# Layer norm, offset-sampled attention, and shared plus top-two routed experts

A Trainium2 kernel in raw Bass, and a series of changes to it. Each change is traced through the code, then its result is given.

The kernel takes 8192 tokens as 64 tiles of 128, grouped into 16 blocks of four tiles, and each engine runs its own instruction stream ordered against the others by semaphores. For each block ACT normalises into one of four slots of xs, DVE and Pool split the result into high and low f16 halves in rows16, PE turns them through the PSUM banks of pA and pB, and the turned copies land in xT for the projections. DVE then picks two experts per token and computes row slots and the attention's sampling, while PE, ACT and DVE run the shared experts. Pool scatters the rows into sorted_rows by indirect DMA, SP loads them back in turns of at most eight ahead, and the engines run the routed jobs. Finished blocks of base are written out by SP, after which Pool adds the routed results onto them by indirect DMA.

## The inputs

The reference program's inputs, by name, type and shape:

~~~text
L0_attn_x: float32 [8, 1024, 128]
L0_attn_W_off: float32 [128, 64]
L0_attn_b_off: float32 [64]
L0_attn_W_attn: float32 [128, 32]
L0_attn_b_attn: float32 [32]
L0_attn_W_out: float32 [128, 128]
L0_attn_b_out: float32 [128]
L0_ffn_router_w: float32 [8, 128]
L0_ffn_expert_bias: float32 [8]
L0_ffn_w1: float32 [8, 256, 128]
L0_ffn_w3: float32 [8, 256, 128]
L0_ffn_w2: float32 [8, 128, 256]
L0_ffn_sw1: float32 [2, 256, 128]
L0_ffn_sw3: float32 [2, 256, 128]
L0_ffn_sw2: float32 [2, 128, 256]
~~~

## The kernel

This version passes the check below. Parts that the changes do not touch are left out, as marked.

~~~python
from contextlib import ExitStack
import numpy as np
import concourse.bass as bass
from concourse import mybir
ALU = mybir.AluOpType
ACT = mybir.ActivationFunctionType
AX = mybir.AxisListType
F32 = mybir.dt.float32
F16 = mybir.dt.float16
I32 = mybir.dt.int32
I16 = mybir.dt.int16
U32 = mybir.dt.uint32
P = 128
BATCH, SEQ = 8, 1024
TOK = BATCH * SEQ
NT = TOK // P
BLK = 512
TPB = BLK // P
NB = TOK // BLK
TPS = SEQ // P
HEADS, POINTS = 8, 4
HP = HEADS * POINTS
E, NSH, HID = 8, 2, 256
NE = E + NSH
CHOICES = 2
PROJ = 2 * HP + E
NQ = 8
RING = 4
RUNS = [(0, 1, 8), (1, 7, 8), (1, 2, 7), (2, 6, 8), (2, 3, 6), (3, 5, 8), (3, 4, 5), (4, 5, 8), (5, 7, 8), (5, 6, 7), (6, 7, 8)]
PAIRS = [(u, v) for u, lo, hi in RUNS for v in range(lo, hi)]
NPAIR = len(PAIRS)
NEWS = [set(PAIRS[g]) - set(PAIRS[g - 1]) for g in range(1, NPAIR)]
assert len(set(PAIRS)) == NPAIR == E * (E - 1) // 2 and all(len(n) == 1 for n in NEWS)
COMER = [None] + [min(n) for n in NEWS]
EXTRAS = NPAIR - 1
TILES = NT
MAIN_STEPS = TILES // 2
XTILES = (EXTRAS + 1) // 2
STEPS = MAIN_STEPS + XTILES
SLOTS = TILES * P
ROWW = 137
CW, DEST = 128, 136
UNROLL = 8
FIELD = 3
PER_WORD = 5
HALF = 3
PER_LOAD = 5
WORDS = -(-TILES // PER_WORD)
XS = 4096.0
WS = 64.0
EPS = 1e-5
LO16, HI16 = 16, 8
GRP = 8
NG = HP // GRP
W1, W3, W2 = 0, HID, 2 * HID
WCOL = 3 * HID
UNITS = TOK // BLK * NSH * 2
ROUND = 8
PARTS = [(0, 2), (2, 5), (5, 10), (10, 16)]
PART_OF = [k for k, (lo, hi) in enumerate(PARTS) for _ in range(lo, hi)]
ROOT_AT = {1: 1, 2: 4, 3: 9}
COPY_FROM = 6
CSUM_BLOCK = 8
ATT = 4
APAIRS = NT // 2
GAP_UNIT, SEG_UNIT, TAB_UNIT, TABLE_UNIT, LOGIT_UNIT, SIZE_UNIT = 3, 6, 10, 12, 12, 14
SPREAD_UNIT = UNITS - 4
REG_LOAD = 4
PACE_FROM, PACE = 9, 50
ADDS = 3
AHEAD, OUT_SEMS = 8, 8
EXTRA_FROM = 8
class Job:
    def __init__(self, t=None, i=None):
        self.t, self.i = t, i
        self.main = t is not None
        self.step = t // 2 if self.main else MAIN_STEPS + i
        self.turns = not self.main or t % 2 == 0
        self.experts = 2 if self.main else min(2, EXTRAS - 2 * i)
        self.cols = self.experts * HID
JOBS = ([Job(t=t) for t in range(EXTRA_FROM)] + [Job(i=i) for i in range(XTILES)]
        + [Job(t=t) for t in range(EXTRA_FROM, TILES)])
NJOB = len(JOBS)
TURN_ORDER = [job.step for job in JOBS if job.turns]
for n, step in enumerate(TURN_ORDER):
    for job in JOBS:
        if job.step == step:
            job.turn = n
for q, job in enumerate(JOBS):
    job.place = q
FIRST_OF_TURN = [min(q for q in range(NJOB) if JOBS[q].turn == n) for n in range(STEPS)]
WRITE_AT = [min(n for n in range(AHEAD, STEPS) if FIRST_OF_TURN[n - AHEAD + 1] >= TPB * (i + 1) // ADDS + 3) for i in range(NB)]
LAST_EXTRA = max(job.place for job in JOBS if not job.main)
LAST_OF_TURN = [max(q for q in range(NJOB) if JOBS[q].turn == n) for n in range(STEPS)]
def comes_back(a):
    return max([g for g in range(a) if COMER[a] in PAIRS[g]], default=-1)
def constants():
    p = np.arange(P)
    b_of, h_of = p // GRP, p % GRP
    ah = np.arange(HI16 * GRP)
    a_of, g_of = ah // GRP, ah % GRP
    token = (np.arange(NT)[None, :] // TPB) * BLK + p[:, None] * TPB + np.arange(NT)[None, :] % TPB
    pairs = np.array(PAIRS)
    sides = (pairs[:, :, None] == np.arange(E)[None, None, :]).reshape(NPAIR, 2 * E)
# ... lines 105 to 113 left out
    wide = lambda v: np.broadcast_to(v[None, :], (P, len(v)))
    return {
        "ident": np.eye(P, dtype=f16),
        "before": (p[:, None] < p[None, :]).astype(f16),
        "ones": np.ones((P, P), f16),
        "low_sel": (p[:, None] % LO16 == b_of[None, :]).astype(f16),
        "high_mask": (p[:, None] // LO16 == a_of[None, :]).astype(f16),
        "same_gather": (h_of[:, None] == g_of[None, :]).astype(f16),
        "from_last": wide(E - np.arange(E)).astype(f32),
        "tile_start": (P * p[:, None]).astype(f32),
        "pair_step": np.broadcast_to(pair_step[None], (P, 2 + 2 * E, NPAIR)).astype(f16),
        "away": away,
        "pack": pack,
        "dest": token.astype(np.int32),
        "ones32": np.ones((P, P), f32),
    }
def past(t, k):
    return not isinstance(t, int) or t >= k
def pipeline(eng, total, unroll, peel, parts, begin=lambda g: None):
    last = max(lag for lag, _ in parts)
    full = total // unroll
    for s in range(unroll * peel):
        if s % unroll == 0:
            begin(s // unroll)
        for lag, part in parts:
            if s >= lag:
                part((s - lag) // unroll, (s - lag) % unroll)
    if peel < full:
        with eng.Fori(peel, full) as g:
            begin(g)
            for r in range(unroll):
                for lag, part in parts:
                    part(g + (r - lag) // unroll, (r - lag) % unroll)
    for s in range(unroll * full, total + last):
        if s % unroll == 0:
            begin(s // unroll)
        for lag, part in parts:
            if s - lag < total:
                part((s - lag) // unroll, (s - lag) % unroll)
def straight(lo, hi, parts):
    for s in range(lo, hi):
        for lag, part, first, last in parts:
            if first <= s - lag < last:
                part((s - lag) // ROUND, (s - lag) % ROUND)
def rounds(eng, lo, hi, parts):
    with eng.Fori(lo, hi) as g:
        for u in range(ROUND):
            for lag, part, _, _ in parts:
                part(g + (u - lag) // ROUND, (u - lag) % ROUND)
def layer_kernel(nc, x, wall, wproj, bproj, w_out, b_out, const, out, sorted_rows, y_rows):
    with ExitStack() as ctx:
        def sb(name, shape, dt):
            return ctx.enter_context(nc.sbuf_tensor(name, shape, dt))
        def sem(name):
            return ctx.enter_context(nc.semaphore(name))
        pAB = ctx.enter_context(nc.psum_tensor("pAB", [P, 4, 512], F32))
        pA, pB = pAB[:, 0:2, :], pAB[:, 2:4, :]
        pY = ctx.enter_context(nc.psum_tensor("pY", [P, 2, 512], F32))
        pV = ctx.enter_context(nc.psum_tensor("pV", [P, 2, 512], F32))
# ... lines 173 to 240 left out
        xe = proj[:].bitcast(I32).rearrange("p t c -> p (t c)")[:, 0:EXTRAS * ROWW].rearrange("p (a w) -> p a w", w=ROWW)
        yt = xT[:].bitcast(F32).rearrange("p i s (t c) -> p (i s t) c", c=P)
        spread = hot_row[:, 0:TILES * 2 * E].rearrange("p (t m) -> p t m", m=2 * E)
        sides = early[:, 512:1536].rearrange("p (t k e) -> p t k e", k=2, e=E)
# ... lines 245 to 249 left out
        tsel = small[:].rearrange("p r c -> p (r c)").bitcast(F16).rearrange("p (g c) -> p g c", g=BATCH * 2)
        rows16 = rows[:].bitcast(F16)
        rows32 = rows[:].bitcast(F32)
        xr16 = xr.bitcast(F16)
        xr32 = xr.bitcast(F32)
# ... lines 255 to 260 left out
        first_in = sem("first_in")
        const_in = sem("const_in")
        w_split_hi = sem("w_split_hi")
        w_split = sem("w_split")
        w2_ready = sem("w2_ready")
        wp_hi = sem("wp_hi")
        share_set = sem("share_set")
        small_split = sem("small_split")
        pool_go = sem("pool_go")
        stats_done = sem("stats_done")
        dv = sem("dv")
        var_ready = sem("var_ready")
        root_ready = sem("root_ready")
        scaled = sem("scaled")
        xs_ready = sem("xs_ready")
        rows_hi = sem("rows_hi")
        rows_lo = sem("rows_lo")
        turned = sem("turned")
        xt_ready = sem("xt_ready")
        xt_low = sem("xt_low")
        proj_done = sem("proj_done")
        proj_read = sem("proj_read")
        meta_init = sem("meta_init")
        scratch_free = sem("scratch_free")
        gap_ready = sem("gap_ready")
        choice_ready = sem("choice_ready")
        gap_exp = sem("gap_exp")
        cw_pair = sem("cw_pair")
        cw_part = sem("cw_part")
        cw_ready = sem("cw_ready")
        seg_ready = sem("seg_ready")
        seg_done = sem("seg_done")
# ... lines 293 to 347 left out
        def rows_landed(eng, step):
            n = TURN_ORDER.index(step)
            before = sum(1 if s < MAIN_STEPS else min(2, EXTRAS - 2 * (s - MAIN_STEPS)) for s in TURN_ORDER[n % AHEAD:n + 1:AHEAD])
            eng.wait_ge(d_in[n % AHEAD], 16 * before)
        def rows16_of(job, k):
            return xr16[:, job.step, k] if job.main else xe16[:, 2 * job.i + k]
        block = ctx.enter_context(nc.Block())
        @block.sync
        def _(sp):
            for q in range(NQ):
                sp.dma_start(base_blk[:, NB // NQ * q:NB // NQ * (q + 1), :],
                             x_blk[NB // NQ * q:NB // NQ * (q + 1)].rearrange("i p w -> p i w")).then_inc(x_in[q], 16)
                if q == NQ // 2 - 1:
                    for r in range(2):
                        sp.dma_start(wraw[:, r, 0:W2], wall[r, :, 0:W2]).then_inc(w_in[r], 16)
            for dst, src in [(wo[:], w_out), (bo_raw[:], b_out.broadcast_to([P, P]))] + [(c[k][:], const[k]) for k in const if k != "ident"]:
                sp.dma_start(dst, src).then_inc(const_in, 16)
            for r in range(2):
                sp.dma_start(second[:, :, r, :], wall[r, :, W2:WCOL].rearrange("p (h c) -> p h c", h=2)).then_inc(w2_ready, 16)
            sp.wait_ge(scratch_free, 1)
            for e in range(NSH, NE):
                sp.dma_start(second[:, :, e, :], wall[e, :, W2:WCOL].rearrange("p (h c) -> p h c", h=2)).then_inc(w2_ready, 16)
            with sp.Fori(1, NE // 2) as g:
                for r in range(2):
                    sp.wait_ge(w_split, 2 * g + r - 1)
                    sp.dma_start(wraw[:, r, 0:W2], wall[bass.ds(2 * g + r, 1), :, 0:W2].rearrange("o p w -> p (o w)")
                                 ).then_inc(w_in[r], 16)
            def write_block(i):
                sp.wait_ge(attn_added, i + 1)
                sp.dma_start(out_blk[i], base_blk[:, i, :]).then_inc(out_done, 16)
            def load_extra(a, landed):
                with sp.register(f"extra{a}") as tile:
                    sp.reg_load(tile, segi[0:1, 1, a:a + 1])
                    at = nc.s_assert_within(sp.snap(tile), 0, TILES - 1, skip_runtime_bounds_check_because="clamped")
                    sp.dma_start(xe[:, a - 1], sorted_tiles[bass.ds(at, 1)].rearrange("o p w -> p (o w)")).then_inc(landed, 16)
            sp.wait_ge(sorted_in, 16 * NT)
            for n, step in enumerate(TURN_ORDER):
                if n >= AHEAD:
                    sp.wait_ge(d_turn, n + 1 - AHEAD)
                if step < MAIN_STEPS:
                    sp.dma_start(xr[:, step], sorted_steps[step]).then_inc(d_in[n % AHEAD], 16)
                else:
                    if step == MAIN_STEPS:
                        sp.wait_ge(hot_ready, BATCH)
                        sp.wait_ge(aw_ready, 2 * BATCH)
                        sp.wait_ge(extras_ready, 1)
                    for a in range(2 * (step - MAIN_STEPS) + 1, min(2 * (step - MAIN_STEPS) + 2, EXTRAS) + 1):
                        load_extra(a, d_in[n % AHEAD])
                for i in range(NB):
                    if n == WRITE_AT[i]:
                        write_block(i)
            sp.wait_ge(out_done, 16 * NB)
        @block.tensor
        def _(pe):
            def turn(g, r):
                i = 4 * g + r
                pe.wait_ge(rows_lo, i + 1)
                if past(i, 2):
                    pe.wait_ge(xt_ready, i - 1)
                if i - 2 >= COPY_FROM:
                    pe.wait_ge(xt_low, i - 1 - COPY_FROM)
                for bank, off in ((pA, 0), (pB, P)):
                    for j in range(TPB):
                        mm = pe.matmul(bank[:, r % 2, j * P:(j + 1) * P],
                                       rows16[:, bass.ds(TPB * i + j, 1), off:off + P].rearrange("p o c -> p (o c)"),
                                       c["ident"][:], start=True, stop=True)
                mm.then_inc(turned, 1)
            def project(g, r):
                i = 4 * g + r
                pe.wait_ge(xt_ready, i + 1)
                if i >= COPY_FROM:
                    pe.wait_ge(xt_low, i + 1 - COPY_FROM)
                if past(i, 2):
                    pe.wait_ge(proj_read, i - 1)
                for j in range(TPB):
                    for m, (s, w) in enumerate(((0, 0), (0, 1), (1, 0), (1, 1))):
                        mm = pe.matmul(pV[:, r % 2, j * PROJ:(j + 1) * PROJ],
                                       xT[:, bass.ds(i, 1), s, j * P:(j + 1) * P].rearrange("p o c -> p (o c)"),
                                       wp[:, w, :], start=(m == 0), stop=(m == 3))
                mm.then_inc(proj_done, 1)
                if i == CSUM_BLOCK:
                    pe.wait_ge(const_in, 16 * n_const)
                    pe.matmul(pY[:, 1, 0:P], c["ones32"][:], wo[:], start=True, stop=True).then_inc(csum_done, 1)
            pe.wait_ge(small_split, 1)
            pipeline(pe, NB, 4, 4, [(0, turn), (1, project)])
            def routing_products(g, u):
                n = ROUND * g + u
# ... lines 435 to 516 left out
            FIRST, SECOND = 2, 4
            FIRST_LEAD = SECOND - FIRST + 1
            loaded = []
            def load_experts(t):
                if t % (PER_WORD * PER_LOAD) == 0:
                    at = t // PER_WORD
                    _, now = nc.values_load_multi_w_load_instructions(
                        words[0:1, 0, at:min(at + PER_LOAD, WORDS)], engines=(mybir.EngineType.PE,), min_val=0,
                        max_val=2 ** (2 * FIELD * PER_WORD) - 1,
                        skip_runtime_bounds_check_because="every field is an expert")
                    loaded.extend(now)
            def expert(t, k):
                at = FIELD * (2 * (t % PER_WORD) + k)
                word = loaded[t // PER_WORD]
                return nc.s_assert_within((word >> at if at else word) % 2 ** FIELD, 0, E - 1,
                                          skip_runtime_bounds_check_because="every field is an expert")
            def first_weight(t, k, s, col):
                e = expert(t, k)
                return flat_w[:, (s * NE + NSH) * WCOL + col:][:, bass.ds(e * WCOL, P)]
            def second_weight(t, k, h):
                e = expert(t, k)
                return flat_w2[:, ((h * NE + NSH) * WCOL + W2) // 2:][:, bass.ds(e * (WCOL // 2), P)]
            def ready_expert(t, k):
                if t < TILES:
                    if k == 0:
                        load_experts(t)
                    pe.lower_val(expert(t, k) * WCOL)
            def ready_first(t, k, col):
                if t < TILES:
                    for s in range(2):
                        pe.lower_ap(first_weight(t, k, s, col), for_matmul_weights=True)
            def ready_second(t, k, h):
                if t < TILES:
                    pe.lower_ap(second_weight(t, k, h))
            def spread_sides():
                pe.wait_ge(spread_ready, 1)
                pe.wait_ge(y_read, NB)
                for b in range(2):
                    mm = pe.matmul(pY[:, b, :], c["ones"][:], spread.rearrange("p t m -> p (t m)")[:, b * BLK:(b + 1) * BLK],
                                   start=True, stop=True)
                mm.then_inc(sides_done, 1)
# ... lines 558 to 596 left out
            def r_second(g, r):
# ... lines 598 to 605 left out
                else:
                    pe.wait_ge(y_read, NB)
                for k in range(job.experts):
                    o = pY[:, q % 2, k * P:(k + 1) * P]
                    for h in range(2):
                        c0 = (2 * k + h) * P
                        if job.main:
                            w = second_weight(job.t, k, h)
                        else:
                            w = second[:, h, NSH + COMER[2 * job.i + k + 1], :]
                        mm = pe.matmul(o, hbuf[:, q % 4, c0:c0 + P], w, start=(h == 0), stop=(h == 1))
# ... lines 617 to 621 left out
            load_experts(0)
            pipeline(pe, NJOB, UNROLL, NJOB // UNROLL, [(0, r_turn), (SECOND, r_second), (FIRST, r_first)])
        @block.scalar
        def _(act):
            for dst, src in [(wp_raw[:], wproj), (c["ident"][:], const["ident"]), (bp[:], bproj)]:
                act.dma_start(dst, src).then_inc(first_in, 16)
            def split_high(g, r):
                act.wait_ge(w_in[r], 16 * (g + 1))
                nc.scalar.activation(whi[:, bass.ds(2 * g + r, 1), 0:W2].rearrange("p o c -> p (o c)"),
                                     wraw[:, r, 0:W2], ACT.Copy, scale=WS).then_inc(w_split_hi, 1)
            def root(k):
                part = slice(TPB * PARTS[k][0], TPB * PARTS[k][1])
                act.wait_ge(var_ready, k + 1)
                nc.scalar.activation(st[:, 5, part], st[:, 4, part], ACT.Sqrt).then_inc(root_ready, 1)
            root(0)
            act.wait_ge(first_in, 16 * 3)
            nc.scalar.activation(wp[:, 0, :], wp_raw[:], ACT.Copy, scale=WS).then_inc(wp_hi, 1)
            def normalise(g, r):
                i = 4 * g + r
                act.wait_ge(scaled, PART_OF[i] + 1)
                if i >= 4:
                    act.wait_ge(rows_lo, i - 3)
                for j in range(TPB):
                    t = TPB * i + j
                    a = nc.scalar.activation(xs[:, r, j, :], base[:, t, :], ACT.Identity, bias=st[:, 1, t:t + 1],
                                             scale=st[:, 7, t:t + 1])
                a.then_inc(xs_ready, 1)
            def turned_copy(g, r):
                i = 4 * g + r
                act.wait_ge(turned, i + 1)
                for s, bank in enumerate((pA, pB) if i < COPY_FROM else (pA,)):
                    a = nc.scalar.copy(xT[:, bass.ds(i, 1), s, :].rearrange("p o c -> p (o c)"), bank[:, r % 2, :])
                a.then_inc(xt_ready, 1)
            def later_roots(g, r):
                for k, step in ROOT_AT.items():
                    if 4 * g + r == step:
                        root(k)
            def shared_high(g, r):
                i = 4 * g + r
                if i == CSUM_BLOCK:
                    act.wait_ge(const_in, 16 * n_const)
                    nc.scalar.copy(bo[:], bo_raw[:]).then_inc(wp_hi, 1)
                if i >= NB - NSH:
                    split_high(0, i - (NB - NSH))
            pipeline(act, NB, 4, 4, [(0, normalise), (1, shared_high), (2, turned_copy), (0, later_roots)])
            def exponentials(g, u):
                n = ROUND * g + u
# ... lines 669 to 685 left out
            def silu_unit(b, u):
                n = 8 * b + u
                act.wait_ge(l1, n + 1)
                if past(n, 2):
                    act.wait_ge(hf_done, n - 1)
                nc.scalar.activation(silu[:, u % 2, :], pA[:, u % 2, :], ACT.Silu,
                                     scale=1 / (XS * WS)).then_inc(silu_done, 1)
            def hot_copy(g, u):
                m = ROUND * (g - ATT) + u
                act.wait_ge(hot_turned, m + 1)
                if past(m, 2):
                    act.wait_ge(v_done, m - 1)
                nc.scalar.copy(hotT[:, u % 2, :], pV16[:, 0, :]).then_inc(hotT_ready, 1)
            def routed_high(g, u):
                if u % 4 == 1:
                    split_high(g - (ATT - 1), u // 4)
# ... lines 702 to 710 left out
            def r_xt(g, r):
                job = JOBS[UNROLL * g + r]
                if not job.turns:
                    return
                act.wait_ge(d_turn, job.turn + 1)
                if job.turn == 0:
                    act.wait_ge(v_done, APAIRS)
                if job.turn >= RING:
                    act.wait_ge(d_l1, LAST_OF_TURN[job.turn - RING] + 1)
                n = 2 if job.main else job.experts
                nc.scalar.copy(xrT[:, job.turn % RING, 0:n], pT16[:, job.turn % 2, 0:n]).then_inc(d_xt, 1)
                if job.turn == 0:
                    act.wait_ge(sides_done, 1)
                    nc.scalar.copy(sides.rearrange("p t k e -> p (t k e)"), pY[:].rearrange("p b c -> p (b c)")).then_inc(sides_ready, 1)
            def r_silu(g, r):
                q = UNROLL * g + r
                job = JOBS[q]
                act.wait_ge(d_a, q + 1)
                if q >= 2:
                    act.wait_ge(d_hf, q - 1)
                else:
                    act.wait_ge(hf_done, UNITS)
                    act.wait_ge(l2, UNITS)
                nc.scalar.activation(silu[:, q % 2, 0:job.cols], pAB[:, 2 * (q % 2), 0:job.cols], ACT.Silu,
                                     scale=1 / (XS * WS)).then_inc(d_silu, 1)
            pipeline(act, NJOB, UNROLL, NJOB // UNROLL, [(0, r_xt), (2, r_silu)])
        @block.gpsimd
        def _(pool):
            nc.gpsimd.memset(share[:], 2.0 / P).then_inc(share_set, 1)
            def rows_low(g, r):
                i = 4 * g + r
                pool.wait_ge(rows_hi, i + 1)
                pool.sem_inc(pool_go, 1)
                nc.gpsimd.tensor_tensor(rows16[:, bass.ds(TPB * i, TPB), P:2 * P], xs[:, r, :, :],
                                        rows16[:, bass.ds(TPB * i, TPB), 0:P], ALU.subtract).then_inc(rows_lo, 1)
            pipeline(pool, NB, 4, 1, [(0, rows_low)])
            pool.wait_ge(const_in, 16 * n_const)
            nc.gpsimd.tensor_copy(rows[:, :, DEST], c["dest"][:]).then_inc(meta_init, 1)
            pool.wait_ge(cw_pair, 1)
            for m, (choice, k) in enumerate(((5, 8), (4, 9))):
                nc.gpsimd.tensor_tensor(r8[:, choice], r8[:, choice], rt[:, k, :].unsqueeze(2).broadcast_to([P, NT, E]),
                                        ALU.mult).then_inc(cw_part, 1)
            pool.wait_ge(cw_part, 2)
            nc.gpsimd.tensor_tensor(rows32[:, :, CW:CW + E], r8[:, 5], r8[:, 4], ALU.add).then_inc(cw_ready, 1)
            pool.wait_ge(slot_ready, 1)
            pool.wait_ge(cw_ready, 1)
            pool.wait_ge(meta_init, 1)
            for t in range(NT):
                pool.wait_ge(hf_done, min(PACE_FROM + t * PACE // NT, UNITS))
                pool.indirect_dma_start(sorted_rows, bass.IndirectOffsetOnAxis(ap=slot[:, t:t + 1].bitcast(U32), axis=0),
                                        rows[:, t, :], None, bounds_check=SLOTS - 1).then_inc(sorted_in, 16)
            for i in range(NB):
                pool.wait_ge(l1, 4 * i + 4)
                nc.gpsimd.memset(yt[:, TPB * i:TPB * (i + 1)], 0.0).then_inc(y_cleared, 1)
            def r_send(job):
                t = job.t
                pool.wait_ge(d_y, max(job.place, LAST_EXTRA) + 1)
                if t >= OUT_SEMS:
                    pool.wait_ge(d_out[t % OUT_SEMS], 16 * (t // OUT_SEMS))
                pool.sem_inc(pool_go, 1)
                pool.indirect_dma_start(out_rows, bass.IndirectOffsetOnAxis(ap=xr[:, job.step, t % 2, DEST:DEST + 1].bitcast(U32), axis=0),
                                        yt[:, t], None, bounds_check=TOK - 1, oob_is_err=False,
                                        compute_op=ALU.add).then_inc(d_out[t % OUT_SEMS], 16)
            pool.wait_ge(out_done, 16 * NB)
            for job in JOBS:
                if job.main:
                    r_send(job)
            for t in range(TILES - OUT_SEMS, TILES):
                pool.wait_ge(d_out[t % OUT_SEMS], 16 * (t // OUT_SEMS + 1))
        @block.vector
        def _(dve):
            v = nc.vector
            steps = [0]
            def then(ins):
                steps[0] += 1
                ins.then_inc(dv, 1)
                dve.wait_ge(dv, steps[0])
            def split_low(g, r):
                row = lambda a: a[:, bass.ds(2 * g + r, 1), 0:W2].rearrange("p o c -> p (o c)")
                dve.wait_ge(w_split_hi, 2 * g + r + 1)
                v.scalar_tensor_tensor(row(wlo), wraw[:, r, 0:W2], WS, row(whi), ALU.mult, ALU.subtract).then_inc(w_split, 1)
            def block_statistics(i):
                if i % (NB // NQ) == 0:
                    dve.wait_ge(x_in[i // (NB // NQ)], 16)
                for t in range(TPB * i, TPB * (i + 1)):
                    ins = v.bn_stats(stats[:, t, :], base[:, t, :])
                ins.then_inc(stats_done, 1)
            def variances(k):
# ... lines 799 to 806 left out
                v.tensor_scalar(st[:, 4, part], st[:, 2, part], 1.0 / P / (2 * XS) ** 2, EPS / (2 * XS) ** 2,
                                ALU.mult, ALU.add).then_inc(var_ready, 1)
            def scales(part):
                row = lambda k: st[:, k, TPB * PARTS[part][0]:TPB * PARTS[part][1]]
                dve.wait_ge(root_ready, part + 1)
                then(v.reciprocal(row(6), row(5)))
                then(v.tensor_tensor(row(6), row(6), row(4), ALU.mult))
                then(v.tensor_tensor(row(6), row(6), row(5), ALU.add))
                then(v.reciprocal(row(7), row(6)))
                v.scalar_tensor_tensor(row(1), row(0), -0.5, row(7), ALU.mult, ALU.mult).then_inc(scaled, 1)
            for i in range(*PARTS[0]):
                block_statistics(i)
# ... lines 819 to 825 left out
            variances(1)
            def later_parts(g, r):
                i = 4 * g + r
                if i == 1:
# ... lines 830 to 833 left out
                    scales(3)
                for later in {1: (5,), 2: (6, 7), 3: (8, 9), 5: (10,), 6: (11,), 7: (12, 13), 8: (14,), 9: (15,)}.get(i, ()):
                    block_statistics(later)
                if i == 4:
                    variances(2)
                if i == 9:
                    variances(3)
                if i == CSUM_BLOCK + 3:
                    dve.wait_ge(csum_done, 1)
                    v.tensor_scalar(csum[:], pY[:, 1, 0:P], 1 / XS, None, ALU.mult)
                    dve.wait_ge(wp_hi, 2)
                    v.tensor_tensor(bo[P // 2:P, :], bo_raw[P // 2:P, :], bo[P // 2:P, :], ALU.subtract).then_inc(small_split, 1)
            def turned_low(g, r):
                i = 4 * g + r
                if i >= COPY_FROM:
                    dve.wait_ge(turned, i + 1)
                    v.tensor_copy(xT[:, i, 1, :], pB[:, r % 2, :]).then_inc(xt_low, 1)
            def rows_high(g, r):
                i = 4 * g + r
                dve.wait_ge(xs_ready, i + 1)
                v.tensor_copy(rows16[:, TPB * i:TPB * (i + 1), 0:P], xs[:, r, :, :]).then_inc(rows_hi, 1)
            def read_projections(g, r):
                i = 4 * g + r
                dve.wait_ge(proj_done, i + 1)
                v.scalar_tensor_tensor(proj[:, bass.ds(TPB * i, TPB), :],
                                       pV[:, r % 2, 0:TPB * PROJ].rearrange("p (j c) -> p j c", c=PROJ), 1 / (XS * WS),
                                       bp[:].unsqueeze(1).broadcast_to([P, TPB, PROJ]),
                                       ALU.mult, ALU.add).then_inc(proj_read, 1)
            def shared_low(g, r):
                i = 4 * g + r
                if i >= NB - NSH:
                    split_low(0, i - (NB - NSH))
            pipeline(dve, NB, 4, 4, [(0, later_parts), (0, rows_high), (2, turned_low), (4, read_projections), (2, shared_low)])
            def hf_unit(b, u):
                n = 8 * b + u
                dve.wait_ge(silu_done, n + 1)
                if past(n, 4):
                    dve.wait_ge(l2, n - 3)
                v.scalar_tensor_tensor(hbuf[:, u % 4, :], pB[:, u % 2, :], 1 / (XS * WS), silu[:, u % 2, :],
                                       ALU.mult, ALU.mult).then_inc(hf_done, 1)
            def add_shared(b, u):
                if u % 4 != 3:
                    return
                i = 2 * b + u // 4
                dve.wait_ge(l2, 4 * i + 4)
                row = base_blk[:, bass.ds(i, 1), :].rearrange("p o w -> p (o w)")
                v.scalar_tensor_tensor(row, pY[:, u // 4, :], 1.0, row, ALU.mult, ALU.add).then_inc(y_read, 1)
            shared_parts = [(0, hf_unit, 0, UNITS), (4, add_shared, 0, UNITS)]
            unit = [0]
            def shared_unit():
                straight(unit[0], unit[0] + 1, shared_parts)
                unit[0] += 1
            dve.wait_ge(proj_read, NB)
            logits = proj[:, :, 2 * HP:PROJ]
            wide8 = lambda a: a.unsqueeze(2).broadcast_to([P, NT, E])
            from_last = c["from_last"][:].unsqueeze(1).broadcast_to([P, NT, E])
            def largest(values, eq, score, out_max, out_rank):
                then(v.tensor_reduce(out_max, values, AX.X, ALU.max))
                then(v.tensor_tensor(eq, values, wide8(out_max), ALU.is_equal))
                then(v.tensor_tensor(score, eq, from_last, ALU.mult))
                then(v.tensor_reduce(out_rank, score, AX.X, ALU.max))
            largest(logits, r8[:, 0], r8[:, 1], rt[:, 0, :], rt[:, 1, :])
            shared_unit()
            then(v.tensor_tensor(r8[:, 5], r8[:, 1], wide8(rt[:, 1, :]), ALU.is_equal))
            then(v.scalar_tensor_tensor(r8[:, 3], r8[:, 5], -1e30, logits, ALU.mult, ALU.add))
            shared_unit()
            largest(r8[:, 3], r8[:, 0], r8[:, 1], rt[:, 2, :], rt[:, 3, :])
# ... lines 901 to 915 left out
            v.memset(seg16[:, 0, 0:1], 0.0)
            then(v.tensor_tensor_scan(scan.rearrange("p g t -> p (g t)"), flat, flat, 0.0, ALU.add, ALU.max))
            then(v.tensor_copy(seg16[:, 0, 1:NPAIR], scan[:, 0:NPAIR - 1, NT - 1]))
            v.tensor_tensor(seg16[:, 1, :], scan[:, :, NT - 1], seg16[:, 0, :], ALU.subtract).then_inc(seg_ready, 1)
            shared_unit()
            dve.wait_ge(gap_exp, 1)
            then(v.tensor_scalar(rt[:, 6, :], rt[:, 5, :], 1.0, None, ALU.add))
            then(v.reciprocal(rt[:, 8, :], rt[:, 6, :]))
            v.tensor_tensor(rt[:, 9, :], rt[:, 8, :], rt[:, 5, :], ALU.mult).then_inc(cw_pair, 1)
            shared_unit()
            assert unit[0] >= SEG_UNIT
            dve.wait_ge(seg_done, 1)
            then(v.scalar_tensor_tensor(seg[:, 0, :], pV[:, 0, 0:NPAIR], -1.0, seg16[:, 0, :], ALU.add, ALU.subtract))
            then(v.tensor_tensor(place, scan, seg[:, 0, :].unsqueeze(2).broadcast_to([P, NPAIR, NT]), ALU.add))
            shared_unit()
            then(v.tensor_tensor(place, place, paired, ALU.mult))
            then(v.tensor_reduce(rt[:, 0, :], place.rearrange("p g t -> p t g"), AX.X, ALU.add))
            v.tensor_copy(slot[:], rt[:, 0, :]).then_inc(slot_ready, 1)
            shared_unit()
            then(v.scalar_tensor_tensor(tab_scr, pV[:, 0, 32:32 + NPAIR].unsqueeze(1).broadcast_to([P, 2 + 2 * E, NPAIR]),
                                        c["tile_start"][:], c["pair_step"][:], ALU.is_le, ALU.mult))
            then(v.tensor_reduce(tab_f[:], tab_scr, AX.X, ALU.add))
            v.tensor_copy(tab16[:], tab_f[:, 0:2]).then_inc(tab_ready, 1)
            first_row = xT[:, 0:NB:2, :, 0].unsqueeze(3).broadcast_to([P, BATCH, 2, HI16 * GRP])
            mask = c["high_mask"][:].unsqueeze(1).unsqueeze(1).broadcast_to([P, BATCH, 2, HI16 * GRP])
            dve.wait_ge(xt_ready, NB)
            dve.wait_ge(xt_low, NB - COPY_FROM)
            then(v.tensor_tensor(tsel.rearrange("p (b s) c -> p b s c", s=2), mask, first_row, ALU.mult))
            shared_unit()
            weight4 = weight.rearrange("p t (h k) -> p t h k", k=POINTS)
            wide4 = lambda a: a.unsqueeze(3).broadcast_to([P, NT, HEADS, POINTS])
            then(v.tensor_reduce(wmax[:, 0], weight4, AX.X, ALU.max))
            shared_unit()
            assert unit[0] >= TAB_UNIT
            dve.wait_ge(tab_done, 1)
            part = lambda k, h: pV[0:1, 0, (k + 2) * P + h * WORDS:(k + 2) * P + (h + 1) * WORDS]
            for h in range(2):
                v.tensor_scalar(words[:, h, :], part(1, h), float(2 ** FIELD), None, ALU.mult)
                then(v.tensor_copy(words[:, 2 + h, :], part(0, h)))
# ... lines 955 to 962 left out
            idx3 = idx.rearrange("p (t k) -> p t k", k=HP)
            v.tensor_scalar(offsets, offsets, 127.5, -128.0, ALU.min, ALU.max).then_inc(clipped, 1)
            shared_unit()
            assert unit[0] >= TABLE_UNIT
# ... lines 967 to 974 left out
            dve.wait_ge(logit_exp, 1)
            then(v.tensor_reduce(wmax[:, 1], weight4, AX.X, ALU.add))
            shared_unit()
            then(v.reciprocal(wmax[:, 0], wmax[:, 1]))
# ... lines 979 to 998 left out
            def one_hot(g, u):
                batch = 2 * (g - ATT) + (u // 4 + 1)
                if u % 4 == 0 and past(batch, 2):
                    dve.wait_ge(hot_turned, 4 * batch - 4)
                src = proj_i16[:, bass.ds(TPS * batch, TPS), 0:HP].rearrange("p t (g h) -> p t g h", h=GRP)
                for k in range(LO16 // 4 * (u % 4), LO16 // 4 * (u % 4 + 1)):
                    ins = v.tensor_scalar(hot[:, (u // 4 + 1) % 2, :, :, k, :], src, float(k), None, ALU.is_equal)
                if u % 4 == 3:
                    ins.then_inc(hot_ready, 1)
# ... lines 1008 to 1032 left out
            def keep_sums(g, u):
                if u % 4 == 3:
                    m = ROUND * (g - ATT) + u
                    dve.wait_ge(v_read, m + 1)
                    v.tensor_copy(attn_all[:, bass.ds(ROUND * (2 * (g - ATT) + u // 4), 8)],
                                  attn[:, u // 4, :]).then_inc(attn_saved, 1)
            def routed_low(g, u):
                if u % 4 == 2:
                    split_low(g - (ATT - 1), u // 4)
# ... lines 1042 to 1059 left out
            def spread_out(g, u):
                if ROUND * g + u == SPREAD_UNIT:
                    dve.wait_ge(hot_turned, 4 * (BATCH - 1))
                    v.tensor_tensor(spread, c["ident"][:, 0:TILES].unsqueeze(2).broadcast_to([P, TILES, 2 * E]),
                                    tab_f[:, 2:2 + 2 * E].unsqueeze(1).broadcast_to([P, TILES, 2 * E]),
                                    ALU.mult).then_inc(spread_ready, 1)
            def table_of_extras(g, u):
                if ROUND * g + u == UNITS - 1:
                    extra_table()
# ... lines 1069 to 1086 left out
            def r_hf(g, r):
                q = UNROLL * g + r
                job = JOBS[q]
                dve.wait_ge(d_l1, q + 1)
                dve.wait_ge(d_silu, q + 1)
                if q >= 4:
                    dve.wait_ge(d_l2, q - 3)
                v.scalar_tensor_tensor(hbuf[:, q % 4, 0:job.cols], pAB[:, 2 * (q % 2) + 1, 0:job.cols], 1 / (XS * WS), silu[:, q % 2, 0:job.cols],
                                       ALU.mult, ALU.mult).then_inc(d_hf, 1)
# ... lines 1096 to 1105 left out
            def side_sums(g, r):
                job = JOBS[UNROLL * g + r]
                if job.main and job.turns:
                    dve.wait_ge(side_parts, job.step + 1)
                    v.tensor_reduce(share_w[:, 2 * job.step:2 * job.step + 2], side_scr[:, job.step % 2], AX.X, ALU.add).then_inc(share_ready, 1)
            def extra_shares(g, r):
                job = JOBS[UNROLL * g + r]
                if job.main:
                    return
                rows_landed(dve, job.step)
                for k in range(job.experts):
                    a = 2 * job.i + k + 1
                    v.tensor_tensor(extra_w[:, a:a + 1], xe32[:, a - 1, CW + COMER[a]:CW + COMER[a] + 1], active[:, a:a + 1],
                                    ALU.mult).then_inc(extra_parts, 1)
            def y_first(g, r):
# ... lines 1121 to 1123 left out
                if q == 0:
                    dve.wait_ge(y_cleared, NB)
                if job.main:
                    dve.wait_ge(share_ready, job.step + 1)
                    if q == LAST_EXTRA + 1:
                        dve.wait_ge(d_y, q)
                    v.scalar_tensor_tensor(yt[:, job.t], pY[:, q % 2, 0:P], share_w[:, job.t, 0:1], yt[:, job.t],
                                           ALU.mult, ALU.add).then_inc(y_half, 1)
                else:
                    a = 2 * job.i + 1
# ... lines 1134 to 1136 left out
                    v.scalar_tensor_tensor(row, pY[:, q % 2, 0:P], extra_w[:, a:a + 1], row, ALU.mult, ALU.add
                                           ).then_inc(y_half if job.experts == 2 else d_y, 1)
            def y_second(g, r):
                job = JOBS[UNROLL * g + r]
                q = job.place
                if job.experts < 2:
                    return
                dve.wait_ge(y_half, q + 1 if q <= LAST_EXTRA else q)
                if job.main:
                    v.scalar_tensor_tensor(yt[:, job.t], pY[:, q % 2, P:2 * P], share_w[:, job.t, 1:2], yt[:, job.t],
                                           ALU.mult, ALU.add).then_inc(d_y, 1)
                else:
                    a = 2 * job.i + 2
# ... lines 1150 to 1152 left out
            def add_attention(tile):
                row = base[:, bass.ds(tile, 1), :].rearrange("p o c -> p (o c)")
                return v.scalar_tensor_tensor(row, csum[:], attn_all[:, bass.ds(tile, 1)], row, ALU.mult, ALU.add)
            def r_attention(g, r):
                q = UNROLL * g + r
                for tile in range(ADDS * q, min(ADDS * (q + 1), NT)):
                    ins = add_attention(tile)
                    if tile % TPB == TPB - 1:
                        ins.then_inc(attn_added, 1)
            dve.wait_ge(y_read, NB)
            dve.wait_ge(attn_saved, BATCH)
            pipeline(dve, NJOB, UNROLL, NJOB // UNROLL, [(5, y_first), (0, r_attention), (0, load_tiles), (2, side_products), (5, y_second), (2, r_hf),
                                                         (3, side_sums), (2, extra_shares)])
def kernel(**inputs):
# ... lines 1167 to 1184 left out
    dram = {k: nc.dram_tensor("in_" + k, v.shape, mybir.dt.from_np(v.dtype), kind="ExternalInput").ap()
            for k, v in arrays.items()}
    out = nc.dram_tensor("out_dram", a["x"].shape, F32, kind="ExternalOutput").ap()
    sorted_rows = nc.dram_tensor("sorted_rows", [SLOTS, ROWW], I32, kind="Internal").ap()
    y_rows = nc.dram_tensor("y_rows", [CHOICES * TOK, P], F32, kind="Internal").ap()
# ... lines 1190 to 1195 left out
~~~

## The check

Each version is built for the chip and then run in the instruction-level simulator with its race detector on. The run must end, and the outputs must be finite and agree with the reference within bounds. A version can fail by a data race (a PSUM bank conflict among them), a semaphore race, a deadlock, NaN or inf, wrong values, a read of memory that it has not written, or a refusal by the build. The simulator fills memory that was never written with NaN and refuses most reads of bytes that still belong to an earlier tile.

## Change 1, to the kernel above

~~~diff
--- before.py
+++ after.py
@@ -59,7 +59,7 @@
 PARTS = [(0, 2), (2, 5), (5, 10), (10, 16)]
 PART_OF = [k for k, (lo, hi) in enumerate(PARTS) for _ in range(lo, hi)]
 ROOT_AT = {1: 1, 2: 4, 3: 9}
-COPY_FROM = 6
+FOURTH_FROM = 11
 CSUM_BLOCK = 8
 ATT = 4
 APAIRS = NT // 2
@@ -67,7 +67,7 @@
 SPREAD_UNIT = UNITS - 4
 REG_LOAD = 4
 PACE_FROM, PACE = 9, 50
-ADDS = 3
+ADDS = 2
 AHEAD, OUT_SEMS = 8, 8
 EXTRA_FROM = 8
 class Job:
@@ -273,11 +273,11 @@
         root_ready = sem("root_ready")
         scaled = sem("scaled")
         xs_ready = sem("xs_ready")
+        xs_fourth = sem("xs_fourth")
         rows_hi = sem("rows_hi")
         rows_lo = sem("rows_lo")
         turned = sem("turned")
         xt_ready = sem("xt_ready")
-        xt_low = sem("xt_low")
         proj_done = sem("proj_done")
         proj_read = sem("proj_read")
         meta_init = sem("meta_init")
@@ -404,8 +404,6 @@
                 pe.wait_ge(rows_lo, i + 1)
                 if past(i, 2):
                     pe.wait_ge(xt_ready, i - 1)
-                if i - 2 >= COPY_FROM:
-                    pe.wait_ge(xt_low, i - 1 - COPY_FROM)
                 for bank, off in ((pA, 0), (pB, P)):
                     for j in range(TPB):
                         mm = pe.matmul(bank[:, r % 2, j * P:(j + 1) * P],
@@ -415,8 +413,6 @@
             def project(g, r):
                 i = 4 * g + r
                 pe.wait_ge(xt_ready, i + 1)
-                if i >= COPY_FROM:
-                    pe.wait_ge(xt_low, i + 1 - COPY_FROM)
                 if past(i, 2):
                     pe.wait_ge(proj_read, i - 1)
                 for j in range(TPB):
@@ -641,7 +637,7 @@
                 act.wait_ge(scaled, PART_OF[i] + 1)
                 if i >= 4:
                     act.wait_ge(rows_lo, i - 3)
-                for j in range(TPB):
+                for j in range(TPB - 1 if i >= FOURTH_FROM else TPB):
                     t = TPB * i + j
                     a = nc.scalar.activation(xs[:, r, j, :], base[:, t, :], ACT.Identity, bias=st[:, 1, t:t + 1],
                                              scale=st[:, 7, t:t + 1])
@@ -649,7 +645,7 @@
             def turned_copy(g, r):
                 i = 4 * g + r
                 act.wait_ge(turned, i + 1)
-                for s, bank in enumerate((pA, pB) if i < COPY_FROM else (pA,)):
+                for s, bank in enumerate((pA, pB)):
                     a = nc.scalar.copy(xT[:, bass.ds(i, 1), s, :].rearrange("p o c -> p (o c)"), bank[:, r % 2, :])
                 a.then_inc(xt_ready, 1)
             def later_roots(g, r):
@@ -737,6 +733,8 @@
         @block.gpsimd
         def _(pool):
             nc.gpsimd.memset(share[:], 2.0 / P).then_inc(share_set, 1)
+            pool.wait_ge(const_in, 16 * n_const)
+            nc.gpsimd.tensor_copy(rows[:, :, DEST], c["dest"][:]).then_inc(meta_init, 1)
             def rows_low(g, r):
                 i = 4 * g + r
                 pool.wait_ge(rows_hi, i + 1)
@@ -744,8 +742,6 @@
                 nc.gpsimd.tensor_tensor(rows16[:, bass.ds(TPB * i, TPB), P:2 * P], xs[:, r, :, :],
                                         rows16[:, bass.ds(TPB * i, TPB), 0:P], ALU.subtract).then_inc(rows_lo, 1)
             pipeline(pool, NB, 4, 1, [(0, rows_low)])
-            pool.wait_ge(const_in, 16 * n_const)
-            nc.gpsimd.tensor_copy(rows[:, :, DEST], c["dest"][:]).then_inc(meta_init, 1)
             pool.wait_ge(cw_pair, 1)
             for m, (choice, k) in enumerate(((5, 8), (4, 9))):
                 nc.gpsimd.tensor_tensor(r8[:, choice], r8[:, choice], rt[:, k, :].unsqueeze(2).broadcast_to([P, NT, E]),
@@ -843,14 +839,20 @@
                     v.tensor_scalar(csum[:], pY[:, 1, 0:P], 1 / XS, None, ALU.mult)
                     dve.wait_ge(wp_hi, 2)
                     v.tensor_tensor(bo[P // 2:P, :], bo_raw[P // 2:P, :], bo[P // 2:P, :], ALU.subtract).then_inc(small_split, 1)
-            def turned_low(g, r):
+            def normalise_fourth(g, r):
                 i = 4 * g + r
-                if i >= COPY_FROM:
-                    dve.wait_ge(turned, i + 1)
-                    v.tensor_copy(xT[:, i, 1, :], pB[:, r % 2, :]).then_inc(xt_low, 1)
+                if i < FOURTH_FROM:
+                    return
+                dve.wait_ge(scaled, PART_OF[i] + 1)
+                dve.wait_ge(rows_lo, i - 3)
+                t = TPB * i + TPB - 1
+                v.tensor_scalar(xs[:, r, TPB - 1, :], base[:, t, :], st[:, 7, t:t + 1], st[:, 1, t:t + 1],
+                                ALU.mult, ALU.add).then_inc(xs_fourth, 1)
             def rows_high(g, r):
                 i = 4 * g + r
                 dve.wait_ge(xs_ready, i + 1)
+                if i >= FOURTH_FROM:
+                    dve.wait_ge(xs_fourth, i + 1 - FOURTH_FROM)
                 v.tensor_copy(rows16[:, TPB * i:TPB * (i + 1), 0:P], xs[:, r, :, :]).then_inc(rows_hi, 1)
             def read_projections(g, r):
                 i = 4 * g + r
@@ -863,7 +865,7 @@
                 i = 4 * g + r
                 if i >= NB - NSH:
                     split_low(0, i - (NB - NSH))
-            pipeline(dve, NB, 4, 4, [(0, later_parts), (0, rows_high), (2, turned_low), (4, read_projections), (2, shared_low)])
+            pipeline(dve, NB, 4, 4, [(0, later_parts), (0, normalise_fourth), (0, rows_high), (4, read_projections), (2, shared_low)])
             def hf_unit(b, u):
                 n = 8 * b + u
                 dve.wait_ge(silu_done, n + 1)
@@ -939,7 +941,6 @@
             first_row = xT[:, 0:NB:2, :, 0].unsqueeze(3).broadcast_to([P, BATCH, 2, HI16 * GRP])
             mask = c["high_mask"][:].unsqueeze(1).unsqueeze(1).broadcast_to([P, BATCH, 2, HI16 * GRP])
             dve.wait_ge(xt_ready, NB)
-            dve.wait_ge(xt_low, NB - COPY_FROM)
             then(v.tensor_tensor(tsel.rearrange("p (b s) c -> p b s c", s=2), mask, first_row, ALU.mult))
             shared_unit()
             weight4 = weight.rearrange("p t (h k) -> p t h k", k=POINTS)
~~~

The change has ACT copy both halves of xT for every block, has DVE normalise each block's last tile from FOURTH_FROM on, moves Pool's DEST copy ahead of rows_low, and lowers ADDS to 2. Two things are to be checked: whether each access of pB and xT formerly guarded by xt_low is ordered by xt_ready, and whether xs[:, r, TPB - 1] is written after its old readers and before its new ones.

In `turned_copy` the pB copy is the second of each pass, behind the pA copy in ACT's strict FIFO queue, and it carries `a.then_inc(xt_ready, 1)`. A count of k therefore covers both halves of blocks 0 to k - 1. `turn` waits for i - 1 before it overwrites the banks of block i - 2, `project` waits for i + 1, and DVE has `dve.wait_ge(xt_ready, NB)` before first_row is read. Sixteen passes supply the sixteen increments, so each access is ordered.

xs has four slots. `dve.wait_ge(rows_lo, i - 3)` means Pool's rows_low(i - 4) has finished with slot r, and that instruction had itself waited for rows_high(i - 4). From block 11 ACT writes tiles 0 to 2 and DVE writes tile 3, so the two outputs are disjoint. xs_fourth gains five increments, for blocks 11 to 15, against waits for 1 to 5 in rows_high, and rows_low follows rows_hi. The old readers are done and the new ones wait. Pool's moved copy waits for constants that SP loads before its first wait, and WRITE_AT is computed from ADDS.

Verdict: it passes the check.

Result: the version passed the check.

## Change 2, to the kernel above

~~~diff
--- before.py
+++ after.py
@@ -404,8 +404,6 @@
                 pe.wait_ge(rows_lo, i + 1)
                 if past(i, 2):
                     pe.wait_ge(xt_ready, i - 1)
-                if i - 2 >= COPY_FROM:
-                    pe.wait_ge(xt_low, i - 1 - COPY_FROM)
                 for bank, off in ((pA, 0), (pB, P)):
                     for j in range(TPB):
                         mm = pe.matmul(bank[:, r % 2, j * P:(j + 1) * P],
@@ -415,8 +413,6 @@
             def project(g, r):
                 i = 4 * g + r
                 pe.wait_ge(xt_ready, i + 1)
-                if i >= COPY_FROM:
-                    pe.wait_ge(xt_low, i + 1 - COPY_FROM)
                 if past(i, 2):
                     pe.wait_ge(proj_read, i - 1)
                 for j in range(TPB):
~~~

The change removes the tensor engine's waits on xt_low from turn and project, leaving its waits on xt_ready in place. Two things are to be checked: whether turn overwrites a half of pB only after turned_low has read the block from two steps earlier, and whether project reads xT[:, i, 1] only after turned_low has written it.

DVE's pipeline lists `(2, turned_low), (4, read_projections)`, so pass s issues turned_low(s - 2) and then read_projections(s - 4). The proj_read increment of read_projections(k) thus stands behind turned_low(k + 2). The Trainium skill's page on PSUM states that the VectorE queue is strict FIFO, so that count covers the earlier copy too.

PE issues project(i - 2) in the pass before turn(i). Its `pe.wait_ge(proj_read, i - 1)`, with i - 2 put in, asks for i - 3 increments. These include read_projections(i - 4), and with it turned_low(i - 2), the reader of the pB bank that turn(i) overwrites. The first place holds.

project(i) asks for i - 1 increments, which include read_projections(i - 2) and so turned_low(i), the writer of xT[:, i, 1]. For block 15 the count is 14: read_projections(13) falls in pass 17, after turned_low(15). ACT's copies stay behind xt_ready, so the second place holds as well.

Verdict: it passes the check.

Result: the version passed the check.

## Change 3, to the kernel above

~~~diff
--- before.py
+++ after.py
@@ -67,7 +67,7 @@
 SPREAD_UNIT = UNITS - 4
 REG_LOAD = 4
 PACE_FROM, PACE = 9, 50
-ADDS = 3
+ADDS = 2
 AHEAD, OUT_SEMS = 8, 8
 EXTRA_FROM = 8
 class Job:
@@ -273,6 +273,7 @@
         root_ready = sem("root_ready")
         scaled = sem("scaled")
         xs_ready = sem("xs_ready")
+        xs_fourth = sem("xs_fourth")
         rows_hi = sem("rows_hi")
         rows_lo = sem("rows_lo")
         turned = sem("turned")
~~~

The change lowers ADDS from 3 to 2, so that r_attention adds fewer tiles per job, and declares a semaphore xs_fourth that nothing uses. Two things are to be checked: whether r_attention still reaches all NT tiles within NJOB jobs, and whether WRITE_AT places each write_block so that its wait on attn_added needs no load queued behind it.

EXTRAS is 27, so XTILES is 14 and NJOB is 8 + 14 + 56 = 78. With ADDS at 2, job q adds tiles 2q and 2q + 1, and jobs 0 to 31 take the NT = 64 tiles once each. `if tile % TPB == TPB - 1` is met 16 times, once per block, so all tiles are reached and attn_added gets to 16.

Block i is complete at r_attention(2i + 1). In that DVE pass y_first(2i - 4) comes first, and it needs PE's r_second(2i - 4), issued after r_turn(2i). The work ahead of the increment thus reaches job 2i. WRITE_AT[i] demands `FIRST_OF_TURN[n - AHEAD + 1]` of at least 2i + 5, so jobs up to 2i belong to turns before n - 7. SP has issued the loads through turn n by then, so none that is needed is queued behind the wait.

For i = 15 the bound is 35. Turn 18 starts at job 22 and later turns step by two, so turn 25 starts at 36, giving n = 32 of STEPS = 46.

Verdict: it passes the check.

Result: the version passed the check.

## Change 4, to the kernel above

~~~diff
--- before.py
+++ after.py
@@ -649,7 +649,7 @@
             def turned_copy(g, r):
                 i = 4 * g + r
                 act.wait_ge(turned, i + 1)
-                for s, bank in enumerate((pA, pB) if i < COPY_FROM else (pA,)):
+                for s, bank in enumerate((pA, pB)):
                     a = nc.scalar.copy(xT[:, bass.ds(i, 1), s, :].rearrange("p o c -> p (o c)"), bank[:, r % 2, :])
                 a.then_inc(xt_ready, 1)
             def later_roots(g, r):
@@ -737,6 +737,8 @@
         @block.gpsimd
         def _(pool):
             nc.gpsimd.memset(share[:], 2.0 / P).then_inc(share_set, 1)
+            pool.wait_ge(const_in, 16 * n_const)
+            nc.gpsimd.tensor_copy(rows[:, :, DEST], c["dest"][:]).then_inc(meta_init, 1)
             def rows_low(g, r):
                 i = 4 * g + r
                 pool.wait_ge(rows_hi, i + 1)
~~~

The change makes turned_copy copy both pA and pB for every block, with turned_low kept, and adds a second copy of c["dest"] into rows ahead of rows_low. Two things are to be checked: whether the accesses of xT[:, i, 1] and pB by ACT and DVE are ordered from COPY_FROM on, and whether the wait on meta_init covers the last write of rows[:, :, DEST] before indirect_dma_start reads it.

From block 6 `turned_copy` reads pA and then pB on ACT, while `turned_low` still reads pB on DVE. Block 6 has r = 2, so both take pB[:, 0, :], bank 2 of pAB, on all partitions. ACT's `act.wait_ge(turned, i + 1)` and DVE's `dve.wait_ge(turned, i + 1)` are released by the same seventh increment. In pass 8 DVE's rows_high(8) has waited for xs_ready at 9, but ACT's pass 8 runs normalise(8) before turned_copy(6), so that count stops short of the pB copy.

The two reads are unordered. The Trainium skill's page on PSUM counts two engines reading one bank and quadrant together as a collision that can return wrong data. The same pair also writes xT[:, 6, 1, :], but each copy reads its source first, so the bank is met first.

The second place holds: Pool's later DEST copy precedes the add that raises cw_ready, and `pool.wait_ge(cw_ready, 1)` precedes the indirect DMA. The fault is on bank 2.

Verdict: it fails with a data race.

Result: the version failed with a data race.

~~~text
PsumBankConflict: PSUM bank conflict (core 0): DVE READ(pAB) and the earlier Activation READ(pAB) both use PSUM bank 2, partitions 0-31, and nothing orders them: the earlier instruction is Activation instruction #57 and engine DVE is only synchronized with Activation instructions through #55. Two engines may not access one 2048-byte PSUM bank within the same 32-partition quadrant at the same time, reads included and whether or not their bytes overlap (here partitions 0-127 on Activation and 0-127 on DVE): the bank is one single-ported RAM per partition and the hardware does not arbitrate. On trn2 the NEFF runs to completion and NRT reports TRAINIUM_NC_ERROR_TYPE_PSUM_COLLISION (NRT_EXEC_COMPLETED_WITH_ERR, code 1004), a colliding read can return corrupted data and a colliding Activation or DVE write is mostly dropped; measured for every pairing of a PE write, an Activation read or write and a DVE read or write in one block, clean across quadrants and across banks. Order the two with a semaphore wait, or put them on different banks. (neuron-cc's scheduler fences such pairs, in a pass concourse does not run; Tile serializes the accesses to each PSUM bank.)
[cut]
~~~

## Change 5, on top of change 1

~~~diff
--- before.py
+++ after.py
@@ -637,7 +637,7 @@
                 act.wait_ge(scaled, PART_OF[i] + 1)
                 if i >= 4:
                     act.wait_ge(rows_lo, i - 3)
-                for j in range(TPB - 1 if i >= FOURTH_FROM else TPB):
+                for j in range(TPB):
                     t = TPB * i + j
                     a = nc.scalar.activation(xs[:, r, j, :], base[:, t, :], ACT.Identity, bias=st[:, 1, t:t + 1],
                                              scale=st[:, 7, t:t + 1])
~~~

The change makes ACT's normalise write all TPB tiles of every block again, while DVE's normalise_fourth still writes the last tile from FOURTH_FROM on. Two things are to be checked: whether the writes of xs[:, r, TPB - 1] by ACT and DVE are ordered with each other, and whether rows_high reads xs only after every write of that block has finished.

At block 11 ACT's `normalise` waits for scaled at 4 and rows_lo at 8, then writes xs[:, 3, 0] to xs[:, 3, 3]. DVE's `normalise_fourth` waits for the same two counts and writes xs[:, 3, 3]. By then DVE has followed ACT through xs_ready at 11, which is normalise(10), and through csum_done, which PE raises after project(8) and so after turned_copy(8) in ACT's pass 10. Both precede normalise(11). The wait for xs_ready at 12 belongs to rows_high(11), which the pipeline lists after `(0, normalise_fourth)`. The two writes of the last tile are unordered, and this is a write-write race.

At the second place rows_high(11) waits for xs_ready at 12, carried by ACT's activation for j = 3, and for xs_fourth at 1. Both writes have finished, and rows_low follows rows_hi, so the reads hold. Both engines compute base times st[:, 7] plus st[:, 1], yet the check counts two unordered writes of the same bytes as a data race.

Verdict: it fails with a data race.

Result: the version failed with a data race.

~~~text
RaceCondition: Single-core race (core 0)
WRITE(units) without proper synchronization with prior op WRITE(units) which is Activation instruction #75, but this WRITE is only synchronized with Activation instructions through #71.
Prior Instruction I-13613 : ACT Activation out=[dt.float32@units_set+1920:[[2048, 128], [1, 128]]] in=[dt.float32@base_set+6016:[[8192, 128], [1, 128]], dt.float32@hot_set+495:[[4096, 128], [1, 1]], dt.float32@hot_set+879:[[4096, 128], [1, 1]], 0] func=ActivationFunctionType.Identity  update:S[xs_ready]++1
[cut]
~~~

## Change 6, on top of change 1

~~~diff
--- before.py
+++ after.py
@@ -742,6 +742,8 @@
                 nc.gpsimd.tensor_tensor(rows16[:, bass.ds(TPB * i, TPB), P:2 * P], xs[:, r, :, :],
                                         rows16[:, bass.ds(TPB * i, TPB), 0:P], ALU.subtract).then_inc(rows_lo, 1)
             pipeline(pool, NB, 4, 1, [(0, rows_low)])
+            pool.wait_ge(const_in, 16 * n_const)
+            nc.gpsimd.tensor_copy(rows[:, :, DEST], c["dest"][:]).then_inc(meta_init, 1)
             pool.wait_ge(cw_pair, 1)
             for m, (choice, k) in enumerate(((5, 8), (4, 9))):
                 nc.gpsimd.tensor_tensor(r8[:, choice], r8[:, choice], rt[:, k, :].unsqueeze(2).broadcast_to([P, NT, E]),
~~~

The change adds, after Pool's rows_low pipeline, another wait on const_in and another copy of c["dest"] into rows[:, :, DEST], which increments meta_init a second time. Two things are to be checked: whether c["dest"] still holds the token numbers when the later copy reads it, and whether that copy has finished before indirect_dma_start reads rows[:, t, :], given the wait for meta_init at 1.

SP's constant loads fill c["dest"], and the repeated wait asks const_in for 16 * n_const, a count already reached. Between the two copies Pool runs sixteen rows_low passes, whose output is `P:2 * P` of rows16, words 64 to 127 of a row, while DEST is word 136. The kernel printed at the top reads c["dest"] at this very point of Pool's queue, behind the same sixteen passes, so the tile is live until then, and in the printed lines only Pool waits on meta_init. Both copies write the same token numbers.

meta_init now reaches 2, and the wait for 1 is met by the earlier copy alone. The later copy is covered by `pool.wait_ge(cw_ready, 1)`: the add that raises cw_ready is issued after it. The Trainium skill's GPSIMD page says that each core finishes its share of one instruction before starting the next, and that an instruction completes only when all eight cores have. When cw_ready is 1, every core is past the later copy, so each row is whole before indirect_dma_start reads it.

Verdict: it passes the check.

Result: the version passed the check.
